# Filler matmuls on the tensor engine at the start, through the pipeline's first group and before the experts, and an earlier spread of the first keys on the pool engine

A Trainium2 kernel in raw Bass, reviewed for correctness before it was run.

## The reference

~~~python
import numpy as np
import jax
import jax.numpy as jnp
def _softmax(x, axis=-1):
    return jax.nn.softmax(x, axis=axis)
def _gelu(x):
    return jax.nn.gelu(x, approximate=True)
def _silu(x):
    return jax.nn.silu(x)
def _sigmoid(x):
    return jax.nn.sigmoid(x)
def _layernorm(x, axis=-1, eps=1e-05):
    m = jnp.mean(x, axis=axis, keepdims=True)
    v = jnp.var(x, axis=axis, keepdims=True)
    return (x - m) / jnp.sqrt(v + eps)
def _scatter_add(tgt, idx, src, axis=0):
    return tgt.at[idx].add(src)
def _segment_sum(src, seg, n):
    return jax.ops.segment_sum(src, seg, n)
kernel_name = 'mk_flamingo_gated_d1_seqx_r4_f23f47'
def setup_inputs(seed: int=0):
    np.random.seed(seed)
    _w = jnp.asarray
    def _rec_inputs():
        import jax
        import jax.numpy as jnp
        _rk = jax.random.key(seed)
        x = -0.0002928 + 1 * jax.random.normal(jax.random.fold_in(_rk, 1), (32, 112, 256), jnp.float32)
        _lenS = 112 - jax.random.randint(jax.random.fold_in(_rk, 7), (32,), 0, max(1, 112 // 4) + 1, jnp.int32)
        _lenS2 = 375 - jax.random.randint(jax.random.fold_in(_rk, 8), (32,), 0, max(1, 375 // 4) + 1, jnp.int32)
        _ctx_1024P = jax.random.normal(jax.random.fold_in(_rk, 11), (32, 16, 256), jnp.float32)
        _ctx_1024c = jax.random.dirichlet(jax.random.fold_in(_rk, 511), 0.3 * jnp.ones((16,), jnp.float32), (32, 375))
        _ctx_1024t = jnp.einsum('bsk,bkd->bsd', _ctx_1024c, _ctx_1024P)
        _ctx_1024t = _ctx_1024t * jax.lax.rsqrt(jnp.mean(jnp.square(_ctx_1024t)) + 1e-12) * 0.953939
        ctx_1024 = -1.39393e-06 + 0.999914 * (_ctx_1024t + 0.3 * jax.random.normal(jax.random.fold_in(_rk, 611), (32, 375, 256), jnp.float32))
        _g = jax.random.normal(jax.random.fold_in(_rk, 9001), (2, 1), jnp.float32)
        _g = jnp.sign(_g) * jnp.maximum(jnp.abs(_g), 1.0) + (_g == 0) * 1.0
        g_xattn = _g[0]
        g_ffn = _g[1]
        return (x, ctx_1024, g_xattn, g_ffn)
    x, ctx_1024, g_xattn, g_ffn = _rec_inputs()
    def _L0_xattn_setup():
        import jax, jax.numpy as jnp
        import numpy as np
        EMBED_DIM = 256
        NUM_HEADS = 16
        HEAD_DIM = EMBED_DIM // NUM_HEADS
        WINDOW = 128
        B, S_Q, S_K = (2, 512, 512)
        def apply_rope(x):
            Dh = x.shape[-1]
            half = Dh // 2
            pos = jnp.arange(x.shape[2], dtype=jnp.float32)
            inv_freq = 1.0 / 10000.0 ** (jnp.arange(0, half, dtype=jnp.float32) / half)
            ang = pos[:, None] * inv_freq[None, :]
            cos = jnp.cos(ang)[None, None, :, :].astype(x.dtype)
            sin = jnp.sin(ang)[None, None, :, :].astype(x.dtype)
            x1, x2 = (x[..., :half], x[..., half:])
            return jnp.concatenate([x1 * cos - x2 * sin, x1 * sin + x2 * cos], axis=-1)
        key = jax.random.key(seed)
        ks = jax.random.split(key, 11)
        scale = 1.0 / np.sqrt(EMBED_DIM)
        inp = {'query': jax.random.normal(ks[0], (B, S_Q, EMBED_DIM), jnp.float32), 'key': jax.random.normal(ks[1], (B, S_K, EMBED_DIM), jnp.float32), 'value': jax.random.normal(ks[2], (B, S_K, EMBED_DIM), jnp.float32), 'Wq': jax.random.normal(ks[3], (EMBED_DIM, EMBED_DIM), jnp.float32) * scale, 'bq': jnp.zeros((EMBED_DIM,), jnp.float32), 'Wk': jax.random.normal(ks[4], (EMBED_DIM, EMBED_DIM), jnp.float32) * scale, 'bk': jnp.zeros((EMBED_DIM,), jnp.float32), 'Wv': jax.random.normal(ks[5], (EMBED_DIM, EMBED_DIM), jnp.float32) * scale, 'bv': jnp.zeros((EMBED_DIM,), jnp.float32), 'Wo': jax.random.normal(ks[6], (EMBED_DIM, EMBED_DIM), jnp.float32) * scale, 'bo': jnp.zeros((EMBED_DIM,), jnp.float32)}
        return inp
    _L0_xattn_all = _L0_xattn_setup()
    _L0_xattn_in = {k: v for k, v in _L0_xattn_all.items() if k in ('Wq', 'bq', 'Wk', 'bk', 'Wv', 'bv', 'Wo', 'bo')}
    del _L0_xattn_all
    def _L0_ffn_setup():
        import jax, jax.numpy as jnp
        import numpy as np
        E, G, TOPK = (32, 16, 2)
        HID, INTER, A_INTER = (256, 512, 128)
        CAP_FACTOR = 1.25
        SCALE = 0.05
        def _stats(x):
            mean = x.mean(-1, keepdims=True)
            std = jnp.std(x, axis=-1, keepdims=True, ddof=1)
            mn = x.min(-1, keepdims=True)
            mx = x.max(-1, keepdims=True)
            l2 = jnp.linalg.norm(x, axis=-1, keepdims=True)
            sp = (jnp.abs(x) < 1e-06).astype(x.dtype).mean(-1, keepdims=True)
            return jnp.concatenate([mean, std, mn, mx, l2, sp], -1)
        key = jax.random.key(seed)
        ks = jax.random.split(key, 8)
        B, N = (4, 256)
        s = lambda k, shape, sc: jax.random.normal(k, shape, jnp.float32) * sc
        return {'x': jax.random.normal(ks[0], (B, N, HID), jnp.float32), 'r1_w': s(ks[1], (HID // 2, HID + 6), 0.02), 'r1_b': jnp.zeros((HID // 2,), jnp.float32), 'r2_w': s(ks[2], (E, HID // 2), 0.02), 'w_up': s(ks[3], (E, 2 * INTER, HID), 0.02), 'w_down': s(ks[4], (E, HID, INTER), 0.02), 'a_up': s(ks[5], (G, 2 * A_INTER, HID), 0.02), 'a_down': s(ks[6], (G, HID, A_INTER), 0.02)}
    _L0_ffn_all = _L0_ffn_setup()
    _L0_ffn_in = {k: v for k, v in _L0_ffn_all.items() if k in ('r1_w', 'r1_b', 'r2_w', 'w_up', 'w_down', 'a_up', 'a_down')}
    del _L0_ffn_all
    return {'x': x, 'ctx_1024': ctx_1024, 'g_xattn': g_xattn, 'g_ffn': g_ffn, 'L0_xattn_Wq': _L0_xattn_in['Wq'], 'L0_xattn_bq': _L0_xattn_in['bq'], 'L0_xattn_Wk': _L0_xattn_in['Wk'], 'L0_xattn_bk': _L0_xattn_in['bk'], 'L0_xattn_Wv': _L0_xattn_in['Wv'], 'L0_xattn_bv': _L0_xattn_in['bv'], 'L0_xattn_Wo': _L0_xattn_in['Wo'], 'L0_xattn_bo': _L0_xattn_in['bo'], 'L0_ffn_r1_w': _L0_ffn_in['r1_w'], 'L0_ffn_r1_b': _L0_ffn_in['r1_b'], 'L0_ffn_r2_w': _L0_ffn_in['r2_w'], 'L0_ffn_w_up': _L0_ffn_in['w_up'], 'L0_ffn_w_down': _L0_ffn_in['w_down'], 'L0_ffn_a_up': _L0_ffn_in['a_up'], 'L0_ffn_a_down': _L0_ffn_in['a_down']}
def reference(x, ctx_1024, g_xattn, g_ffn, L0_xattn_Wq, L0_xattn_bq, L0_xattn_Wk, L0_xattn_bk, L0_xattn_Wv, L0_xattn_bv, L0_xattn_Wo, L0_xattn_bo, L0_ffn_r1_w, L0_ffn_r1_b, L0_ffn_r2_w, L0_ffn_w_up, L0_ffn_w_down, L0_ffn_a_up, L0_ffn_a_down):
    import jax
    import jax.numpy as jnp
    def _L0_xattn_ref(query, key, value, Wq, bq, Wk, bk, Wv, bv, Wo, bo):
        import jax, jax.numpy as jnp
        import numpy as np
        EMBED_DIM = 256
        NUM_HEADS = 16
        HEAD_DIM = EMBED_DIM // NUM_HEADS
        WINDOW = 128
        B, S_Q, S_K = (2, 512, 512)
        def apply_rope(x):
            Dh = x.shape[-1]
            half = Dh // 2
            pos = jnp.arange(x.shape[2], dtype=jnp.float32)
            inv_freq = 1.0 / 10000.0 ** (jnp.arange(0, half, dtype=jnp.float32) / half)
            ang = pos[:, None] * inv_freq[None, :]
            cos = jnp.cos(ang)[None, None, :, :].astype(x.dtype)
            sin = jnp.sin(ang)[None, None, :, :].astype(x.dtype)
            x1, x2 = (x[..., :half], x[..., half:])
            return jnp.concatenate([x1 * cos - x2 * sin, x1 * sin + x2 * cos], axis=-1)
        Bq, Sq, D = query.shape
        Sk = key.shape[1]
        H, Dh = (NUM_HEADS, HEAD_DIM)
        def proj(x, W, b):
            return (x @ W.T + b).reshape(x.shape[0], x.shape[1], H, Dh).transpose(0, 2, 1, 3)
        q = apply_rope(proj(query, Wq, bq))
        k = apply_rope(proj(key, Wk, bk))
        v = proj(value, Wv, bv)
        q = q * Dh ** (-0.5)
        scores = jnp.einsum('bhqd,bhkd->bhqk', q, k)
        q_idx = jnp.arange(Sq)[:, None]
        kv_idx = jnp.arange(Sk)[None, :]
        rel = kv_idx - q_idx
        mask = (rel > 0) | (rel < -WINDOW)
        mask4 = mask[None, None, :, :]
        neg = jnp.finfo(scores.dtype).min
        scores = jnp.where(mask4, neg, scores)
        probs = jax.nn.softmax(scores, axis=-1)
        all_masked = jnp.all(mask4, axis=-1, keepdims=True)
        probs = jnp.where(all_masked, jnp.zeros((), probs.dtype), probs)
        out = jnp.einsum('bhqk,bhkd->bhqd', probs, v)
        out = out.transpose(0, 2, 1, 3).reshape(Bq, Sq, D)
        return out @ Wo.T + bo
    def _L0_ffn_ref(x, r1_w, r1_b, r2_w, w_up, w_down, a_up, a_down):
        import jax, jax.numpy as jnp
        import numpy as np
        E, G, TOPK = (32, 16, 2)
        HID, INTER, A_INTER = (256, 512, 128)
        CAP_FACTOR = 1.25
        SCALE = 0.05
        def _stats(x):
            mean = x.mean(-1, keepdims=True)
            std = jnp.std(x, axis=-1, keepdims=True, ddof=1)
            mn = x.min(-1, keepdims=True)
            mx = x.max(-1, keepdims=True)
            l2 = jnp.linalg.norm(x, axis=-1, keepdims=True)
            sp = (jnp.abs(x) < 1e-06).astype(x.dtype).mean(-1, keepdims=True)
            return jnp.concatenate([mean, std, mn, mx, l2, sp], -1)
        B, N, C = x.shape
        xf = x.reshape(-1, C)
        T = xf.shape[0]
        cap = int(CAP_FACTOR * T / E)
        ri = jnp.concatenate([xf, _stats(xf)], -1)
        h = jax.nn.gelu(ri @ r1_w.T + r1_b, approximate=False)
        probs = jax.nn.softmax(h @ r2_w.T, -1)
        topp, topi = jax.lax.top_k(probs, TOPK)
        wnorm = topp / topp.sum(-1, keepdims=True)
        eids = jnp.arange(E)
        hit = topi[..., None] == eids
        routed = hit.any(1)
        Wc = jnp.where(hit, wnorm[..., None], 0.0).sum(1)
        score = jnp.where(routed, probs, -jnp.inf)
        idx = jnp.argsort(-score, axis=0)[:cap].T
        valid = jnp.take_along_axis(routed.T, idx, 1)
        w = jnp.take_along_axis(Wc.T, idx, 1) * valid
        xe = xf[idx]
        up = jnp.einsum('eci,eji->ecj', xe, w_up)
        gate, upv = jnp.split(up, 2, axis=-1)
        hact = jax.nn.silu(gate) * upv
        ye = jnp.einsum('ecj,eoj->eco', hact, w_down)
        out = jnp.zeros((T, C), xf.dtype).at[idx.reshape(-1)].add((w[..., None] * ye).reshape(-1, C))
        Wmask = jnp.zeros((T, E), xf.dtype).at[idx, eids[:, None]].add(w)
        gw = SCALE * Wmask.reshape(T, G, E // G).sum(-1)
        aup = jnp.einsum('tc,gjc->tgj', xf, a_up)
        ag, av = jnp.split(aup, 2, axis=-1)
        ah = jax.nn.silu(ag) * av
        ay = jnp.einsum('tgj,goj->tgo', ah, a_down)
        out = out + jnp.einsum('tg,tgo->to', gw, ay)
        return out.reshape(B, N, C)
    x = x + jnp.tanh(g_xattn[0]) * _L0_xattn_ref(_layernorm(x, axis=-1), ctx_1024, ctx_1024, L0_xattn_Wq, L0_xattn_bq, L0_xattn_Wk, L0_xattn_bk, L0_xattn_Wv, L0_xattn_bv, L0_xattn_Wo, L0_xattn_bo)
    x = x + jnp.tanh(g_ffn[0]) * _L0_ffn_ref(_layernorm(x, axis=-1), L0_ffn_r1_w, L0_ffn_r1_b, L0_ffn_r2_w, L0_ffn_w_up, L0_ffn_w_down, L0_ffn_a_up, L0_ffn_a_down)
    return x
_drawn_inputs = setup_inputs
def setup_inputs(seed=0):
    import zlib
    import numpy as np
    out = dict(_drawn_inputs(seed))
    spreads = {'L0_xattn_bq': (0.0, 0.451),
     'L0_xattn_bk': (0.0, 0.8),
     'L0_xattn_bv': (0.0, 0.1),
     'L0_xattn_bo': (0.0, 0.1),
     'L0_ffn_r1_b': (0.0, 0.8)}
    factors = {'L0_ffn_r1_w': 6.894,
     'L0_ffn_r2_w': 6.897,
     'L0_ffn_w_up': 6.885,
     'L0_ffn_w_down': 6.885,
     'L0_ffn_a_up': 8.0,
     'L0_ffn_a_down': 8.0}
    for name, (base, spread) in spreads.items():
        noise = np.random.default_rng([zlib.crc32(name.encode()), seed]).standard_normal(out[name].shape)
        drawn = base * np.exp(spread * noise) if base else spread * noise
        out[name] = jnp.asarray(drawn.astype(out[name].dtype))
    for name, factor in factors.items():
        out[name] = (out[name] * factor).astype(out[name].dtype)
    return out
~~~

## The kernel before

This version passed the check below.

Parts that the change does not touch are left out, as marked.

~~~python
from contextlib import ExitStack
import numpy as np
import concourse.bass as bass
from concourse import mybir
F32 = mybir.dt.float32
BF16 = mybir.dt.bfloat16
I32 = mybir.dt.int32
ALU = mybir.AluOpType
ACT = mybir.ActivationFunctionType
X = mybir.AxisListType.X
NB, T, C = 32, 112, 256
NH, DH = 16, 16
WINDOW = 128
assert T <= WINDOW
GB = 4
NG = NB // GB
NT = GB * T
HU = 4
NU = NH // HU
GU = GB * NU
VE = DH + 1
NE, NGRP, INTER, AINTER = 32, 16, 512, 128
HID = 128
NST = 6
TOKENS = NB * T
CAP = int(1.25 * TOKENS / NE)
HC = CAP // 2
ROW = C + NE + 1
BIG = float(1 << 20)
NCH, CHB = 4, NB // 4
DIGITS, DBITS, ROUNDS, CANDS = 3, 10, 5, 3
ABOVE = float(2 << DBITS)
KE = INTER // 128
KD = KE + 1
WE_COLS = 2 * 2 * INTER + KE * C
WA_COLS = 2 * 2 * AINTER + C
SCALE = 0.05
TAB = {}
_at = 0
for _name, _n in (("ident", 128), ("cos", T), ("sin", T), ("causal", T), ("lower", T), ("rev", NE),
                  ("slot0", NE), ("parity", 2), ("chunk", 128)):
    TAB[_name] = slice(_at, _at + _n)
    _at += _n
TAB_COLS = _at
def table():
    t = np.zeros((128, TAB_COLS), np.float32)
    t[:, TAB["ident"]] = np.eye(128)
    half = DH // 2
    freq = (1.0 / 10000.0 ** (np.arange(half, dtype=np.float32) / half)).astype(np.float32)
    ang = np.arange(T, dtype=np.float32)[None, :] * freq[:, None]
    row = np.arange(128)
    t[:, TAB["cos"]] = np.cos(ang)[row % half]
    t[:, TAB["sin"]] = np.sin(ang)[row % half] * np.where(row % DH < half, -1.0, 1.0)[:, None]
    q = np.arange(T)
    t[:T, TAB["causal"]] = np.where(q[None, :] > q[:, None], -1e30, 0.0)
    t[:T, TAB["lower"]] = q[:, None] < q[None, :]
    t[:, TAB["rev"]] = NE - np.arange(NE)
    t[:, TAB["slot0"]] = CAP * np.arange(NE) + BIG
    t[:, TAB["parity"]] = (row[:, None] // DH) % 2 == np.arange(2)[None, :]
    t[:, TAB["chunk"]] = (row[:, None] % NE) == (row[None, :] % NE)
    return t
def search_table():
# ... lines 63 to 74 left out
def wait(eng, sem, value):
    if not (isinstance(value, int) and value <= 0):
        eng.wait_ge(sem, value)
class Plain:
# ... lines 79 to 97 left out
FRONT = [(0, "K", 0), (2, "K", 1), (3, "V", 0), (5, "X", 0), (6, "X", 1), (7, "Q", 0), (8, "Q", 1), (13, "V", 1)]
OUT = sorted([(NU * b + 8, "A", b) for b in range(GB)] + [(NU * b + 9, "O", b) for b in range(GB)])
ROUTE = [(GU + 10, "T", 0), (GU + 11, "T", 1), (GU + 14, "S", 0), (GU + 15, "H", 0)]
KINDS = (FRONT, OUT, ROUTE)
FIRST = (0, 0, 1)
STEPS = GU
TURN, WEIGH, ATT = 2, 3, 3
ROTATE = (1, 5, 8, 10)
LN1_STATS, LN1_APPLY = 0, 3
GELU, GELU_TAIL, SHIFTED = 0, 5, (5, 7)
LOGITS = {2: (0,), 3: (1,), 4: (2, 3), 6: (4, 5)}
CHOOSE = {9: (0, 1), 10: (2,), 11: (3,), 12: (4, 5), 13: (6,), 14: (7,), 15: (8, 9)}
LN2_APPLY, XF_STATS = 7, {9: ("mean",), 11: ("zeros0",), 12: ("zeros1",), 13: ("min", "max")}
def at_step(s, lag, front, own, prev):
    found = []
    for kind, items in enumerate(KINDS):
# ... lines 114 to 122 left out
    return found
def unit_at(s, lag, own, prev):
    u = s - lag
    return [(0, u)] if u >= 0 and own and u < GU else [(1, u + GU)] if u < 0 and prev else []
BS, BT, BO, BM = (0, 1), (2, 3), 4, (5, 6, 7)
POOL_LINKS, DVE_LINKS = 22, 38
# ... lines 129 to 135 left out
def program(nc, d, ctx):
    def sb(name, shape, dt=F32):
        return ctx.enter_context(nc.sbuf_tensor(name, shape, dt))
    def sem(name):
        return ctx.enter_context(nc.semaphore(name))
# ... lines 141 to 148 left out
    banks = [ctx.enter_context(nc.psum_tensor(f"bank{i}", [128, 512], F32)) for i in range(8)]
    ARENA = 25440
# ... lines 151 to 204 left out
    sc_flat = sc.rearrange("p j c e -> p (j c e)")
    col = [take(T, [NB]) for _ in range(8)]
    assert used[0] <= free_early
    w2 = take(T, [NB, NE])
    se = take(128, [CHB * T])
    F16 = mybir.dt.float16
# ... lines 211 to 221 left out
    thd, thr, cgt = take(NE, [NE]), take(T, [NE]), take(T, [NE])
    ge = take(T, [2, NE, NB], BF16)
    inc = take(T, [2, NE, NB], BF16)
    fresh = take(T, [2, NE, NB], BF16)
    lowb, onesb = take(T, [T], BF16), take(T, [T], BF16)
    ones = take(128, [T])
    dest = take(T, [2, NB], I32)
    used[0] = 0
    xr = [take(HC, [2, ROW]) for _ in range(4)]
# ... lines 231 to 240 left out
    s_fo = sem("filling_out")
    s_setup, s_gate = sem("vector_setup"), sem("gates_ready")
    s_xin = sem("x_in")
    s_ctx = [sem("ctx_in0"), sem("ctx_in1")]
# ... lines 245 to 258 left out
    x_rows = d["x"].rearrange("(n p) c -> p n c", p=T)
    o_rows = d["out"][0:TOKENS, :].rearrange("(n p) c -> p n c", p=T)
    block = ctx.enter_context(nc.Block())
    plain = Plain(sem("waits_carried"))
    GV = {}
    for s, per in ((s_mv1, 1), (s_rs1, 1), (s_xn, 1), (s_xb, 1), (s_xnt, 2), (s_proj, 4), (s_rot, 4),
                   (s_rope, 4), (s_kz, 4 * GB), (s_v, 2), (s_s, GU), (s_mx, GU), (s_exp, GU), (s_ptr, GU),
                   (s_pte[0], GU // 2), (s_pte[1], GU // 2), (s_pv, GU), (s_att, GB),
                   (s_attt, GB), (s_x1, GB), (s_ln2, 1), (s_ln2a, 1), (s_mean, 1), (s_rs2, 1), (s_mv3, 1), (s_st, 1),
                   (s_xft, 3), (s_xout, 16), (s_xfc, 16)):
        GV[s] = per * NG
    GV[s_xfc] += 1
    for kind in range(3):
        GV[s_m[kind]] = NG * len(KINDS[kind])
        GV[s_mf[kind]] = FIRST[kind] + NG * len(KINDS[kind])
    def attention_done(eng):
        for s, v in GV.items():
            eng.wait_ge(s, v)
    def groups(eng_fori, body, chain=None, per_trip=0):
        body(-1, 1, True, False, False)
        body(0, 0, True, True, False)
        with eng_fori(0, (NG - 2) // 2) as i:
            if chain:
                chain.enter(i, per_trip)
            body(2 * i + 1, 1, True, True, True, i + 2)
            body(2 * i + 2, 0, True, True, True, i + 2)
            if chain:
                chain.leave((NG - 2) // 2)
        body(NG - 1, 1, False, True, True)
        body(NG, 0, False, False, True)
    w_sem = [sem("experts_in0"), sem("experts_in1")]
    s_pair = sem("pair_done")
    s_xs, s_xr = sem("rows_dispatched"), [sem(f"xr_in{i}") for i in range(4)]
    s_added = sem("rows_added")
    def load_pair(p, slot):
        for j in range(2):
            nc.sync.dma_start(we[slot][j][:], d["w_experts"][2 * p + j]).then_inc(w_sem[slot], 16)
        nc.sync.dma_start(wa[slot][:], d["w_adapters"][p]).then_inc(w_sem[slot], 16)
    s_h, s_lg, s_sub, s_e = sem("gelu_ready"), sem("logits_ready"), sem("logits_shifted"), sem("exp_of_logits")
    s_dig, s_ones, s_scr, s_set = sem("digits_in"), sem("ones_ready"), sem("scores_by_token"), sem("scores_turned")
    s_cnt, s_tot, s_thd, s_thr = sem("chunk_counts"), sem("totals"), sem("thresholds"), sem("thresholds_spread")
    s_ge, s_inc, s_slot, s_dest = sem("compared"), sem("prefix_ready"), sem("slots_counted"), sem("destinations")
    s_cand, s_cmp = sem("candidates"), sem("scores_to_compare")
    EARLY = (NG - 2) * GB
    LATE = slice(EARLY, NB)
    def gelu(g):
        h = hpre[:, g * NT:(g + 1) * NT]
        nc.scalar.activation(h, h, ACT.Gelu).then_inc(s_h, 1)
    def routing_scalar(act):
        def shifted_exp(rows, count):
            act.wait_ge(s_sub, count)
            nc.scalar.activation(w0[:, rows, :], w0[:, rows, :], ACT.Exp).then_inc(s_e, 1)
        attention_done(act)
        gelu(NG - 1)
        shifted_exp(LATE, 3)
        act.wait_ge(s_set, 1)
        nc.scalar.copy(se[:, 0:GB * T], banks[2][:, 0:GB * T])
        nc.scalar.copy(se[:, GB * T:], banks[3][:, 0:GB * T]).then_inc(s_set, 1)
        for k in range(DIGITS):
            with nc.scalar.Fori(0, ROUNDS) as r:
                act.wait_ge(s_cand, (ROUNDS + 1) * k + r + 1)
                nc.scalar.activation(junk[2], live[k], ACT.Sign, bias=cand[:, 3:4],
                                     accum_out=cnt[:, 2:3]).then_inc(s_cnt, 1)
    def logits(pe, rows, bank, start=0):
        for b in range(rows.start, rows.stop):
            pe.wait_ge(s_h, b // GB + 1)
            at = start + (b - rows.start) * NE
            last = nc.tensor.matmul(banks[bank][0:T, at:at + NE], hpre[:, b * T:(b + 1) * T], r2t[:],
                                    start=True, stop=True)
        last.then_inc(s_lg, 1)
    def routing_tensor(pe):
        attention_done(pe)
        logits(pe, LATE, BS[0])
        pe.wait_ge(s_scr, 1)
        for j in range(CHB):
            last = nc.tensor.transpose(banks[2 + j // GB][:, (j % GB) * T:(j % GB + 1) * T],
                                       sc_flat[:, j * 128:(j + 1) * 128], ident[0:T, 0:T])
        last.then_inc(s_set, 1)
        with nc.tensor.Fori(0, DIGITS * ROUNDS) as r:
            pe.wait_ge(s_cnt, 2 * r + 2)
            nc.tensor.matmul(banks[4][:, 0:CANDS], tab[:, TAB["chunk"]], cnt, start=True, stop=True).then_inc(s_tot, 1)
        pe.wait_ge(s_thd, 1)
        nc.tensor.matmul(banks[5][0:T, 0:NE], ones[0:NE], thd, start=True, stop=True).then_inc(s_thr, 1)
        part_of = lambda a, w, q: a[:, w, :, q * 16:(q + 1) * 16].rearrange("p e b -> p b e")
        pe.wait_ge(s_ge, 1)
        pe.wait_ge(s_inc, 1)
        for w in range(2):
            for q in range(2):
                out = banks[2 * w + q][0:T, :]
                nc.tensor.matmul(out, lowb, part_of(ge, w, q), start=True, stop=False)
                nc.tensor.matmul(out, onesb, part_of(inc, w, q), start=False, stop=True)
        nc.tensor.matmul(banks[6][0:T, 0:NE], onesb, inc[:, 0, :, NB - 1], start=True, stop=True).then_inc(s_slot, 1)
    over_b = lambda a, n: a.unsqueeze(1).to_broadcast([T, n, NE])
    over_e = lambda a: a.unsqueeze(2).to_broadcast([T, a.shape[1], NE])
# ... lines 353 to 359 left out
    def choose(dve, link, rows, part, count):
        n = rows.stop - rows.start
        c = [a[:, rows] for a in col]
        p, u, v = (a[:, rows, :] for a in (prb, w0, w1))
        rev = over_b(tab[0:T, TAB["rev"]], n)
        values, top, hit = (p, c[4], h1[:, rows, :]) if part < 5 else (u, c[5], h2[:, rows, :])
        if part == 0:
# ... lines 367 to 397 left out
    def routing_vector(dve, link):
        attention_done(dve)
        nc.vector.memset(ones, 1.0).then_inc(s_ones, 1)
        nc.vector.memset(onesb, 1.0).then_inc(s_ones, 1)
        nc.vector.tensor_scalar(lowb, tab[0:T, TAB["lower"]], -1.0, None, ALU.add).then_inc(s_ones, 1)
        link(nc.vector.memset(fresh, 1.0))
        link(nc.vector.memset(fresh[:, :, :, 0], 0.0))
# ... lines 405 to 498 left out
    LAST = NE - 4
    def experts_sync(sp):
        def load_rows(e, slot):
            nc.sync.dma_start(xr[slot], d["slots"][e]).then_inc(s_xr[slot], 16)
        sp.wait_ge(s_xs, 16 * 2 * NB)
        for e in range(4):
            load_rows(e, e)
# ... lines 506 to 512 left out
    def experts_pool(pool, link):
# ... lines 514 to 523 left out
        for b in range(NB):
            if b % CHB == 0:
                pool.wait_ge(s_dest, b // CHB + 1)
            for k in range(2):
                nc.gpsimd.indirect_dma_start(slots, bass.IndirectOffsetOnAxis(ap=dest[:, k, b:b + 1], axis=0),
                                             xf_all[:, b, :], None, bounds_check=NE * CAP - 1,
                                             oob_is_err=False).then_inc(s_xs, 16)
        def expert(e, j):
            pool.wait_ge(s_yr, e + 1)
# ... lines 533 to 568 left out
    def experts_vector(dve, link):
# ... lines 570 to 576 left out
        def expert(e, j, first):
            for k in range(KD):
                if k == 1 and not first:
                    turned(e - 1, (j - 1) % 4)
                n, m = KD * e + k, KD * j + k
# ... lines 582 to 599 left out
    def experts_tensor(pe):
        def turn_rows(e, j, loads):
            pe.wait_ge(s_xr[j], 16 * loads)
            wait(pe, s_xet, e)
            for c in range(2):
                for h in range(2):
                    last = nc.tensor.transpose(banks[4][:, c * CAP + h * HC:c * CAP + (h + 1) * HC],
                                               xr[j][:, h, c * 128:(c + 1) * 128], ident[0:HC, 0:HC])
            last.then_inc(s_xrt, 1)
        def up(e, j, k):
# ... lines 610 to 612 left out
            for part in range(2):
                for c in range(2):
                    col0 = c * 2 * width + part * width + at
                    last = nc.tensor.matmul(banks[m % 4][:, part * CAP:(part + 1) * CAP], w[:, col0:col0 + 128],
                                            xet[j % 2][:, c, :], start=(c == 0), stop=(c == 1))
            last.then_inc(s_up, 1)
        def down(e, j, k):
# ... lines 620 to 623 left out
            for o in range(2):
                last = nc.tensor.matmul(banks[5 + o][:, 0:CAP], w[:, col0 + o * 128:col0 + (o + 1) * 128],
                                        hh[j % 2][:, k, :], start=(k == 0), stop=(k == KD - 1))
            if k == KD - 1:
                last.then_inc(s_yt, 1)
        def turn_back(e, j):
            pe.wait_ge(s_yts, e + 1)
            wait(pe, s_yr, e)
            for h in range(2):
                for o in range(2):
                    last = nc.tensor.transpose(banks[7][0:HC, h * C + o * 128:h * C + (o + 1) * 128],
                                               yt[j % 2][:, o, h * HC:(h + 1) * HC], ident)
            last.then_inc(s_yw, 1)
        def four(i, loads, first, last_four):
            for j in range(4):
                e = 4 * i + j
                if j % 2 == 0:
                    pe.wait_ge(w_sem[j // 2], 48 * loads)
                pe.wait_ge(s_xet, e + 1)
                for k in range(KD):
                    up(e, j, k)
                    if k == 0 and not (first and j == 0):
                        turn_back(e - 1, (j - 1) % 4)
                    if k >= 2:
                        down(e, j, k - 2)
                if j < 3:
                    turn_rows(e + 1, j + 1, loads)
                elif not last_four:
                    turn_rows(e + 1, 0, loads + 1)
                down(e, j, KD - 2)
                down(e, j, KD - 1)
                if j % 2 == 1:
                    pe.wait_ge(s_yt, e + 1)
                    pe.sem_inc(s_pair, 1)
        turn_rows(0, 0, 1)
        four(0, 1, True, False)
        with nc.tensor.Fori(1, NE // 4 - 1) as i:
            four(i, i + 1, False, False)
        four(NE // 4 - 1, NE // 4, False, True)
        turn_back(NE - 1, 3)
    @block.sync
    def _(sp):
        nc.sync.dma_start(ctxt[0], d["ctx"][0]).then_inc(s_ctx[0], 16)
        nc.sync.dma_start(wk, d["wk"]).then_inc(s_first, 16)
        nc.sync.dma_start(gates[:, 0:2], d["gates"].partition_broadcast(128)).then_inc(s_gl, 16)
        nc.sync.dma_start(bqk, d["bqk"]).then_inc(s_first, 16)
        nc.sync.dma_start(xin, x_rows[:, 0:GB, :]).then_inc(s_xin, 16)
        nc.sync.dma_start(tab[:], d["table"]).then_inc(s_tab, 16)
        nc.sync.dma_start(gbo, d["bo"].partition_broadcast(T)).then_inc(s_first, 16)
        nc.sync.dma_start(bvb, d["bv"].partition_broadcast(T)).then_inc(s_const, 16)
        for dst, name in ((wv, "wv"), (wq, "wq"), (wo, "wo"), (r1t, "r1t"), (r1s, "r1s"), (r1b, "r1b"),
                          (r2t[:], "r2t")):
            nc.sync.dma_start(dst, d[name]).then_inc(s_const, 16)
        def fill_slots():
            sp.wait_ge(s_filled, 2)
            with nc.sync.Fori(0, NE) as e:
                nc.sync.dma_start(d["slots"][e], fill).then_inc(s_fo, 16)
            nc.sync.dma_start(d["out"][TOKENS:TOKENS + CAP, :].rearrange("(s p) c -> p s c", p=HC),
                              zero).then_inc(s_fo, 16)
        def group(g, par, front, own, prev, _=1):
            if front and own:
                wait(sp, s_v, 2 * g)
                plain(sp)
                wait(sp, s_proj, 4 * g)
                plain(sp)
# ... lines 689 to 693 left out
                nc.sync.dma_start(xin, x_rows[:, bass.ds(GB * (g + 1), GB), :]).then_inc(s_xin, 16)
                if not prev:
                    fill_slots()
                    load_pair(0, 0)
            if prev:
                wait(sp, s_x1, GB * g)
                plain(sp)
                nc.sync.dma_start(o_rows[:, bass.ds(GB * (g - 1), GB), :], x1[1 - par]).then_inc(s_xout, 16)
            if prev:
                wait(sp, s_ln2a, g)
                plain(sp)
# ... lines 705 to 712 left out
    def _(pool):
        link = Chain(pool, s_pool)
        link(nc.gpsimd.memset(hpre[0:HC, 0:2 * ROW + 2 * C], 0.0))
        nc.gpsimd.iota(fill[:, :, ROW - 1].bitcast(I32), pattern=[[HC, 2]], base=TOKENS,
                       channel_multiplier=1).then_inc(s_filled, 1)
        nc.gpsimd.iota(xf_all[:, :, ROW - 1].bitcast(I32), pattern=[[T, NB]], base=0,
                       channel_multiplier=1).then_inc(s_filled, 1)
        nc.gpsimd.memset(half_pow[:, 0:4], -0.5)
# ... lines 721 to 733 left out
        def rope(n, par, z):
            wait(pool, s_rot, 4 * n + z + 1)
            link(nc.gpsimd.tensor_tensor(prot[z % 2].rearrange("p (b t) -> p b t", b=GB),
                                         prot[z % 2].rearrange("p (b t) -> p b t", b=GB),
                                         tab[:, TAB["sin"]].unsqueeze(1).to_broadcast([128, GB, T]), ALU.mult))
            if z < 2:
                wait(pool, s_kz, 4 * GB * (n - 1))
# ... lines 741 to 744 left out
            signal(pool, nc.gpsimd.tensor_tensor(dst, pcos[z % 2], prot[z % 2], ALU.add), s_rope, 4 * n + z + 1)
        def spread(n, par, b):
            if b == 0:
                wait(pool, s_rope, 4 * n + 2)
            wait(pool, s_s, GU * n + NU * (b - 1))
            for r in range(4):
                rows = slice(32 * r, 32 * r + 32)
                signal(pool, nc.gpsimd.tensor_tensor(
                    kz[b % 2][rows, :, 2 * r:2 * r + 2, :],
                    kt[par][rows, :, b * T:(b + 1) * T].unsqueeze(2).to_broadcast([32, 2, 2, T]),
                    tab[rows, TAB["parity"]].unsqueeze(1).unsqueeze(3).to_broadcast([32, 2, 2, T]),
                    ALU.mult), s_kz, 4 * (GB * n + b) + r + 1)
        def ln2_rstd(r):
            wait(pool, s_ln2, r + 1)
            plain(pool)
            link(nc.gpsimd.tensor_scalar(tmp4, mv2[:, :, 1], 1e-5, None, ALU.add))
            signal(pool, nc.gpsimd.tensor_tensor(rs2, tmp4, half_pow[:, 0:4], ALU.pow), s_rs2, r + 1)
        def router_stats(r):
            wait(pool, s_mean, r + 1)
            plain(pool)
            link(nc.gpsimd.tensor_scalar(tmp4, mv3[:, :, 1], float(C) / (C - 1), None, ALU.mult))
            link(nc.gpsimd.tensor_tensor(st[:, :, 1], tmp4, half_pow[:, 4:8], ALU.pow))
            link(nc.gpsimd.tensor_tensor(tmp4, mv3[:, :, 0], mv3[:, :, 0], ALU.mult))
            link(nc.gpsimd.tensor_tensor(tmp4, tmp4, mv3[:, :, 1], ALU.add), plain)
            link(nc.gpsimd.tensor_scalar(tmp4, tmp4, float(C), None, ALU.mult))
            signal(pool, nc.gpsimd.tensor_tensor(st[:, :, 4], tmp4, half_pow[:, 4:8], ALU.pow), s_st, r + 1)
        def group(g, par, front, own, prev, _=1):
            if own:
                spread(g, par, 1)
            if front:
                ln1_rstd(g + 1)
                rope(g + 1, 1 - par, 0)
            if own:
                spread(g, par, 2)
            if front:
                rope(g + 1, 1 - par, 1)
            if prev:
                ln2_rstd(g - 1)
            if front:
                rope(g + 1, 1 - par, 2)
            if own:
                spread(g, par, 3)
            if prev:
                router_stats(g - 1)
            if front:
                rope(g + 1, 1 - par, 3)
                if not own:
                    spread(g + 1, 1 - par, 0)
                add_bias(g + 1, 1 - par)
                if own:
                    spread(g + 1, 1 - par, 0)
        for i in range(2):
            nc.gpsimd.memset(kz[i], 0.0).then_inc(s_zeros, 1)
        pool.wait_ge(s_zeros, 2)
        pool.wait_ge(s_tab, 16)
        groups(nc.gpsimd.Fori, group, link, POOL_LINKS)
        experts_pool(pool, link)
    @block.scalar
    def _(act):
        act.wait_ge(s_gl, 16)
        nc.scalar.activation(gates[:, 0:2], gates[:, 0:2], ACT.Tanh).then_inc(s_gate, 1)
        act.wait_ge(s_gate, 3)
        def item(q, par, kind, what, j, n):
            src = banks[BM[kind]]
            wait(act, s_m[kind], len(KINDS[kind]) * q + n + 1)
            if what == "X":
                if j == 0:
                    wait(act, s_proj, 4 * q)
                nc.scalar.copy(xnt[:, :, 2 * j * T:2 * (j + 1) * T],
                               src[:, 0:4 * T].rearrange("p (c t) -> p c t", c=2)).then_inc(s_xnt, 1)
                act.wait_ge(s_xnt, 2 * q + j + 1)
                act.sem_inc(s_mf[kind], 1)
            elif what in "KQ":
                z = j + (2 if what == "Q" else 0)
                wait(act, s_rot, 4 * q + z - 1)
                nc.scalar.activation(proj[z % 2], src[:, 0:NT], ACT.Identity, bias=bqk[:, z:z + 1],
                                     scale=1.0 if z < 2 else DH ** -0.5).then_inc(s_proj, 1)
                act.wait_ge(s_proj, 4 * q + z + 1)
# ... lines 823 to 828 left out
            elif what == "S":
                nc.scalar.copy(stt, src[0:NST, 0:NT]).then_inc(s_xft, 1)
                act.wait_ge(s_xft, 3 * q + 3)
                act.sem_inc(s_mf[kind], 1)
# ... lines 833 to 837 left out
            elif what == "H":
                act.wait_ge(s_fo, 16 * (NE + 1))
                nc.scalar.activation(hpre[:, bass.ds(q * NT, NT)], src[:, 0:NT], ACT.Identity,
                                     bias=r1b[:, 0:1]).then_inc(s_mf[kind], 1)
        def group(g, par, front, own, prev, _=1):
            for s in range(STEPS):
                for back, u in unit_at(s, TURN, own, prev):
                    if u % 2 == 1:
                        wait(act, s_ptr, GU * (g - back) + u + 1)
# ... lines 847 to 849 left out
                if own:
                    wait(act, s_mx, GU * g + s + 1)
                    wait(act, s_ptr, GU * g + s - 1)
                    for j in range(HU):
                        last = nc.scalar.activation(pr[s % 2][:, j, :], banks[BS[s % 2]][0:T, j * T:(j + 1) * T],
                                                    ACT.Exp, bias=nmx[s % 2][:, j:j + 1])
                    last.then_inc(s_exp, 1)
                for kind, back, what, j, n in at_step(s, 0, front, own, prev):
                    if what not in "VO":
                        item(g - back, (par + back) % 2, kind, what, j, n)
                if own and not front and s == GELU:
                    act.wait_ge(s_mf[2], FIRST[2] + len(ROUTE) * EARLY // GB)
                    for early in range(EARLY // GB):
                        gelu(early)
                if own and not front and s == SHIFTED[-1] + 1:
                    act.wait_ge(s_sub, 2)
                    nc.scalar.activation(w0[:, 0:EARLY, :], w0[:, 0:EARLY, :], ACT.Exp).then_inc(s_e, 1)
                if not own and not front and s == GELU_TAIL:
                    act.wait_ge(s_mf[2], FIRST[2] + len(ROUTE) * (NG - 1))
                    gelu(NG - 2)
# ... lines 870 to 873 left out
    def _(dve):
        link = Chain(dve, s_dve)
        for par in range(2):
            nc.vector.memset(vx[par], 1.0).then_inc(s_setup, 1)
        dve.wait_ge(s_tab, 16)
        nc.vector.tensor_copy(identb, tab[0:T, TAB["ident"]][:, 0:T]).then_inc(s_setup, 1)
        nc.vector.tensor_copy(causalb, tab[0:T, TAB["causal"]]).then_inc(s_setup, 1)
        dve.wait_ge(s_setup, 4)
        dve.wait_ge(s_gate, 1)
        dve.wait_ge(s_first, 16 * 3)
        nc.vector.tensor_scalar(gates[:, 2:3], gates[:, 1:2], 0.5, None, ALU.mult).then_inc(s_setup, 1)
        nc.vector.tensor_scalar(gbo, gbo, gates[0:T, 0:1], None, ALU.mult).then_inc(s_gate, 1)
        nc.vector.tensor_scalar(bqk[:, 2:4], bqk[:, 2:4], DH ** -0.5, None, ALU.mult).then_inc(s_gate, 1)
# ... lines 887 to 948 left out
        def xf_stats(r, part):
# ... lines 950 to 963 left out
            else:
# ... lines 965 to 972 left out
                if part == "zeros1":
                    link(nc.vector.tensor_scalar(st[:, :, 5], st[:, :, 5], 1.0 / C, None, ALU.mult))
        def group(g, par, front, own, prev, _=1):
            for s in range(STEPS):
                for back, u in unit_at(s, WEIGH + ATT + 1, own, prev):
# ... lines 978 to 984 left out
                if own:
                    wait(dve, s_s, GU * g + s + 1)
                    nc.vector.tensor_reduce(nmx[s % 2], banks[BS[s % 2]][0:T, 0:HU * T].rearrange(
                        "p (h k) -> p h k", h=HU), X, ALU.max, negate=True).then_inc(s_mx, 1)
                for back, u in unit_at(s, TURN, own, prev):
                    if u % 2 == 0:
# ... lines 991 to 1023 left out
    def _(pe):
        def item(q, par, loads, kind, what, j, n):
            out = banks[BM[kind]]
            wait(pe, s_mf[kind], FIRST[kind] + len(KINDS[kind]) * q + n)
            if what in "XT":
# ... lines 1029 to 1033 left out
                for c in range(2):
                    for h in range(2):
                        last = nc.tensor.transpose(out[:, (2 * c + h) * T:(2 * c + h + 1) * T],
                                                   rows[:, 2 * j + h, c * 128:(c + 1) * 128], ident[0:T, 0:T])
            elif what in "KQ":
# ... lines 1039 to 1043 left out
                for c in range(2):
                    last = nc.tensor.matmul(out[:, 0:NT], w[:, c, j * 128:(j + 1) * 128], src[:, c, :],
                                            start=(c == 0), stop=(c == 1))
            elif what == "A":
                wait(pe, s_att, GB * q + j + 1)
                for c in range(2):
                    last = nc.tensor.transpose(out[:, c * T:(c + 1) * T], att[:, c * 128:(c + 1) * 128],
                                               ident[0:T, 0:T])
            elif what == "O":
                wait(pe, s_attt, GB * q + j + 1)
                for c in range(2):
                    last = nc.tensor.matmul(out[0:T, 0:C], attt[:, c, :], wo[:, c, :],
                                            start=(c == 0), stop=(c == 1))
            elif what == "V":
                pe.wait_ge(s_ctx[par], 16 * loads)
                for h in range(2):
                    for c in range(2):
                        last = nc.tensor.matmul(out[0:T, h * C:(h + 1) * C],
                                                ctxt[par][:, c, (2 * j + h) * T:(2 * j + h + 1) * T], wv[:, c, :],
                                                start=(c == 0), stop=(c == 1))
            elif what == "S":
                wait(pe, s_st, q + 1)
                wait(pe, s_mv3, q + 1)
                for b in range(GB):
                    last = nc.tensor.transpose(out[0:NST, b * T:(b + 1) * T], st[:, b, :], ident[0:T, 0:T])
            elif what == "H":
                wait(pe, s_xft, 3 * (q + 1))
                for c in range(2):
                    nc.tensor.matmul(out[:, 0:NT], r1t[:, c, :], xft[:, c, :], start=(c == 0), stop=False)
                last = nc.tensor.matmul(out[:, 0:NT], r1s, stt, start=False, stop=True)
            last.then_inc(s_m[kind], 1)
        def scores(g, par, s):
            b, k = s // NU, s % NU
            out = banks[BS[s % 2]][0:T, 0:HU * T]
            if s == 0:
                wait(pe, s_rope, 4 * (g + 1))
            if k == 0:
                wait(pe, s_kz, 4 * (GB * g + b + 1))
            nc.tensor.matmul(out, identb, causalb.unsqueeze(1).to_broadcast([T, HU, T]), start=True, stop=False)
            t, h = divmod(HU * k, 8)
            nc.tensor.matmul(out, qt[par][:, t, b * T:(b + 1) * T], kz[b % 2][:, t, h:h + HU, :],
                             start=False, stop=True).then_inc(s_s, 1)
        def turn(q, u):
            wait(pe, s_exp, GU * q + u + 1)
            wait(pe, s_pte[u % 2], GU // 2 * q + u // 2)
            for j in range(HU):
                last = nc.tensor.transpose(banks[BT[u % 2]][0:T, j * T:(j + 1) * T], pr[u % 2][:, j, :],
                                           ident[0:T, 0:T])
            last.then_inc(s_ptr, 1)
        def weigh(q, par, u):
            b, k = u // NU, u % NU
            if u == 0:
                wait(pe, s_v, 2 * (q + 1))
            if k == 0:
                wait(pe, s_att, GB * q + b)
            wait(pe, s_pte[u % 2], GU // 2 * q + u // 2 + 1)
            for j in range(HU):
                h = HU * k + j
                last = nc.tensor.matmul(banks[BO][0:T, h * VE:(h + 1) * VE], prt[u % 2][:, j, :],
                                        vx[par][:, b, h, :], start=True, stop=True)
            last.then_inc(s_pv, 1)
        def group(g, par, front, own, prev, loads=1):
            for s in range(STEPS):
                for back, u in unit_at(s, TURN, own, prev):
                    turn(g - back, u)
                if own:
                    scores(g, par, s)
                for kind, back, what, j, n in at_step(s, 0, front, own, prev):
                    if what == "V" and j == 0 and not own:
                        pe.wait_ge(s_const, 16 * 8)
                        pe.wait_ge(s_tab, 16)
                        pe.wait_ge(s_setup, 4)
                    item(g - back, (par + back) % 2, loads, kind, what, j, n)
                for back, u in unit_at(s, WEIGH, own, prev):
                    weigh(g - back, (par + back) % 2, u)
                for early in LOGITS.get(s, ()) if own and not front else ():
                    if early == 0:
                        pe.wait_ge(s_mf[0], len(FRONT) * NG)
                    if early == GB:
                        pe.wait_ge(s_sub, 1)
                    logits(pe, slice(early * GB, (early + 1) * GB), BM[0], early % GB * GB * NE)
        pe.wait_ge(s_first, 16 * 3)
        pe.sem_inc(s_mf[2], FIRST[2])
        groups(nc.tensor.Fori, group)
        routing_tensor(pe)
        experts_tensor(pe)
def kernel(**inputs):
    import concourse.bacc as bacc
    from concourse.bass_utils import run_bass_kernel_spmd
    a = {n: np.asarray(v) for n, v in inputs.items()}
    halves = lambda w: np.ascontiguousarray(w.T.reshape(2, 128, -1).transpose(1, 0, 2))
    up = a["L0_ffn_w_up"].transpose(0, 2, 1).reshape(NE, 2, 128, 2 * INTER).transpose(0, 2, 1, 3).reshape(NE, 128, -1)
    down = a["L0_ffn_w_down"].transpose(0, 2, 1).reshape(NE, KE, 128, C).transpose(0, 2, 1, 3).reshape(NE, 128, -1)
    aup = a["L0_ffn_a_up"].transpose(0, 2, 1).reshape(NGRP, 2, 128, 2 * AINTER).transpose(0, 2, 1, 3)
    adown = a["L0_ffn_a_down"].transpose(0, 2, 1)
    r1 = a["L0_ffn_r1_w"]
    ctx_t = a["ctx_1024"][:, :T].transpose(2, 0, 1).reshape(2, 128, NG, NT).transpose(2, 1, 0, 3)
    arrays = {
        "x": a["x"].reshape(TOKENS, C),
        "ctx": ctx_t,
        "table": table(),
        "search": search_table(),
        "wq": halves(a["L0_xattn_Wq"]), "wk": halves(a["L0_xattn_Wk"]),
        "wv": halves(a["L0_xattn_Wv"]), "wo": halves(a["L0_xattn_Wo"]),
        "bqk": np.concatenate([a["L0_xattn_bk"].reshape(2, 128), a["L0_xattn_bq"].reshape(2, 128)]).T,
        "bv": a["L0_xattn_bv"], "bo": a["L0_xattn_bo"],
        "gates": np.concatenate([a["g_xattn"], a["g_ffn"]]),
        "r1t": halves(r1[:, :C]), "r1s": r1[:, C:].T, "r1b": a["L0_ffn_r1_b"].reshape(HID, 1),
        "r2t": a["L0_ffn_r2_w"].T,
        "w_experts": np.concatenate([up, down], axis=2),
        "w_adapters": np.concatenate([aup.reshape(NGRP, 128, -1), adown], axis=2),
    }
    arrays = {f"{n}_in": np.ascontiguousarray(v) for n, v in arrays.items()}
    nc = bacc.Bacc("TRN2", target_bir_lowering=False, num_devices=1)
    d = {n[:-3]: nc.dram_tensor(n, v.shape, mybir.dt.from_np(v.dtype), kind="ExternalInput").ap()
         for n, v in arrays.items()}
    d["out"] = nc.dram_tensor("rows_out", (TOKENS + CAP, C), F32, kind="ExternalOutput").ap()
    slots = nc.dram_tensor("slots", (NE * CAP, ROW), F32).ap()
# ... lines 1162 to 1164 left out
    r = run_bass_kernel_spmd(nc, [arrays], core_ids=[0])
    return r.results[0]["rows_out"][:TOKENS].reshape(NB, T, C)
~~~

## The change

The change keeps the PE array busy during stretches where it used to idle, so that its clock is already up when real matmuls arrive. Filler matmuls go to `banks[BS[0]]`, which holds nothing live at those times. They read `vx[1]`, which is still all ones, during start-up and `tab` before the experts. On the pool engine the first batch's keys are spread into `kz[0]` as soon as both K tiles are rotated, rather than after the Q tiles, so that the first scores can start earlier.

~~~diff
--- before.py
+++ after.py
@@ -28,8 +28,9 @@
 ROW = C + NE + 1
 BIG = float(1 << 20)
 NCH, CHB = 4, NB // 4
 DIGITS, DBITS, ROUNDS, CANDS = 3, 10, 5, 3
+WARM = 12
 ABOVE = float(2 << DBITS)
 KE = INTER // 128
 KD = KE + 1
 WE_COLS = 2 * 2 * INTER + KE * C
@@ -285,8 +286,11 @@
             if chain:
                 chain.leave((NG - 2) // 2)
         body(NG - 1, 1, False, True, True)
         body(NG, 0, False, False, True)
+    def keep_warm(times, data):
+        for _ in range(times):
+            nc.tensor.matmul(banks[BS[0]][0:T, 0:NT], data[:, 0:T], data[:, 0:NT], start=True, stop=True)
     w_sem = [sem("experts_in0"), sem("experts_in1")]
     s_pair = sem("pair_done")
     s_xs, s_xr = sem("rows_dispatched"), [sem(f"xr_in{i}") for i in range(4)]
     s_added = sem("rows_added")
@@ -654,8 +658,10 @@
                 down(e, j, KD - 1)
                 if j % 2 == 1:
                     pe.wait_ge(s_yt, e + 1)
                     pe.sem_inc(s_pair, 1)
+        pe.wait_ge(s_xs, 16 * 2 * NB)
+        keep_warm(WARM // 4, tab)
         turn_rows(0, 0, 1)
         four(0, 1, True, False)
         with nc.tensor.Fori(1, NE // 4 - 1) as i:
             four(i, i + 1, False, False)
@@ -777,8 +783,10 @@
             if own:
                 spread(g, par, 2)
             if front:
                 rope(g + 1, 1 - par, 1)
+                if not own:
+                    spread(g + 1, 1 - par, 0)
             if prev:
                 ln2_rstd(g - 1)
             if front:
                 rope(g + 1, 1 - par, 2)
@@ -787,10 +795,8 @@
             if prev:
                 router_stats(g - 1)
             if front:
                 rope(g + 1, 1 - par, 3)
-                if not own:
-                    spread(g + 1, 1 - par, 0)
                 add_bias(g + 1, 1 - par)
                 if own:
                     spread(g + 1, 1 - par, 0)
         for i in range(2):
@@ -1113,16 +1119,21 @@
                         pe.wait_ge(s_const, 16 * 8)
                         pe.wait_ge(s_tab, 16)
                         pe.wait_ge(s_setup, 4)
                     item(g - back, (par + back) % 2, loads, kind, what, j, n)
+                    if not own and not prev:
+                        keep_warm(3, ones_like)
                 for back, u in unit_at(s, WEIGH, own, prev):
                     weigh(g - back, (par + back) % 2, u)
                 for early in LOGITS.get(s, ()) if own and not front else ():
                     if early == 0:
                         pe.wait_ge(s_mf[0], len(FRONT) * NG)
                     if early == GB:
                         pe.wait_ge(s_sub, 1)
                     logits(pe, slice(early * GB, (early + 1) * GB), BM[0], early % GB * GB * NE)
+        pe.wait_ge(s_setup, 2)
+        ones_like = vx[1].rearrange("p b h e -> p (b h e)")[:, 0:NT].bitcast(BF16)
+        keep_warm(WARM, ones_like)
         pe.wait_ge(s_first, 16 * 3)
         pe.sem_inc(s_mf[2], FIRST[2])
         groups(nc.tensor.Fori, group)
         routing_tensor(pe)
~~~

## The check

The check is the build for the chip, then a run in the instruction-level simulator with its race detector on. The run must end, and the outputs must be finite and agree with the reference within bounds. The ways it can end:

A. it passes
B. a data race: two accesses to the same memory (SBUF, PSUM or DRAM) that nothing orders, a PSUM bank conflict among them
C. a semaphore race: a wait that different increments can meet, or an increment or clear that is not ordered with a wait and can change what the wait sees
D. deadlock or hang: instructions wait on each other for ever, whether the build finds the cycle, the simulator stops, or the run times out
E. NaN or inf turns up in an output or on the way
F. wrong values: finite, but they differ from the reference by more than the check allows
G. a read of memory that was never written or still holds another tile's data, or an access out of bounds
H. the build refuses the kernel: no space, an operand or instruction that the hardware rules do not allow, or a check of the builder such as low-precision accumulation
I. the chip stops the program with an error

## The review, before the run

**PSUM bank 0 at start-up and in group -1.** `keep_warm` writes `banks[0][0:112, 0:448]`. The guard `if not own and not prev` holds only for `body(-1, 1, True, False, False)`. The call for `NG` has `prev=True`, and every loop trip has `own=True`. In group -1 the front items use `BM = (5, 6, 7)`, and no engine touches `BS` until `scores(0, 0, 0)`. That write comes from the same PE queue and has `start=True`. DVE reads bank 0 only after `s_s`. The count is 12 + 8·3 = 36 fillers, all before the first score.

**PSUM bank 0 before the experts.** This is the riskiest reuse, because routing leaves slot counts in banks 0 to 3 for DVE. PE now runs `pe.wait_ge(s_xs, 16 * 2 * NB)`, which is 1024. The pool loop issues exactly 64 scatters of 16 each, so the wait needs all of them. The scatters sit behind `pool.wait_ge(s_dest, b // CHB + 1)`, up to 4, and the destinations are what DVE computes from those banks. DVE's reads are therefore ordered before the filler through `s_dest` and `s_xs`. The DVE lines are hidden, but a read of the counts after the last destination would have no use.

The next writer of bank 0 is `up(0, 0, 0)`, on PE and later in order, with its own `start=(c == 0)`. The wait adds no cycle: `turn_rows(0, 0, 1)` already needs `s_xr[0]`, which SP raises only after the same `s_xs` value.

**`vx[1]` as filler data.** DVE's first two instructions are the memsets that raise `s_setup` to 1 and 2, and PE waits for 2. The third and fourth increments come later on the same in-order DVE queue. The kernel already relies on such in-order counts, for example `s_mx` and `s_s`, where the producer may run one unit ahead.

Group -1 fills parity 0 (`1 - par` = 0). The first real write to `vx[1]` belongs to group 1. It follows V matmuls that PE issues after every filler, and the Trainium skill's page "TensorE: Matmul & The Clock Gate" says matmuls complete in program order. The read is closed on both sides.

**Shapes and dtypes.** One `vx` row holds 4·16·17 = 1088 elements, so `[:, 0:NT]` with 448 is inside. If `vx` is fp32, the bf16 view has 896 columns of 0 and 1; if it is bf16, 448 ones. Both serve `0:T` and `0:NT`. The operands are K=112, M=112, N=448, below one bank's 512 columns. A size-changing `bitcast` is the only builder question; the arena's `take(..., BF16)` suggests that such views already exist.

`tab` has 128 + 4·112 + 32 + 32 + 2 + 128 = 770 columns, all loaded by DMA. Columns 0:448 include causal entries of -1e30. With the identity as stationary operand the output equals those entries, finite and never read. `tab` is still live then, since `ident` serves the expert transposes.

**Closure.** `ones_like` is assigned before `groups(nc.tensor.Fori, group)` runs `group`, so the name is bound.

**The moved `spread(0, 0, 0)`.** It waits for `s_rope` at 4·0 + 2 = 2, which pool itself has raised after `rope(0, 0, 0)` and `rope(0, 0, 1)`. Those two produce both K tiles that `spread` reads. Its `s_s` wait value is negative and is skipped. `kz[0]` is zeroed behind `s_zeros`, and the parity columns are behind `s_tab`.

It raises `s_kz` to 1 through 4 as before, and group 0 continues at 5. `rope` for z = 2 and 3 needs nothing from it. `spread` uses `signal`, not `link`, and the move is outside the loop, so `POOL_LINKS` per trip is unchanged.

**Numerics.** No real operand changes, and each real accumulation group in bank 0 begins with `start=True`, so filler sums cannot leak into it.

The place that deserves the least trust is the reuse of bank 0 before the experts, because the DVE code that drains it is not shown.

A 88%, B 4%, C 2%, D 1%, E 1%, F 1%, G 1%, H 2%, I 0%.

Forecast: A

## The result

The version passed the check.

## An earlier try

An earlier version of this change produced NaN or inf:

~~~text
NonfiniteError: tab has 280 nan elements, 0.5580357142857143%
~~~

From that version to this one:

~~~diff
--- before.py
+++ after.py
@@ -282,19 +282,18 @@
             if chain:
                 chain.enter(i, per_trip)
             body(2 * i + 1, 1, True, True, True, i + 2)
             body(2 * i + 2, 0, True, True, True, i + 2)
             if chain:
                 chain.leave((NG - 2) // 2)
         body(NG - 1, 1, False, True, True)
         body(NG, 0, False, False, True)
     def keep_warm(times, data):
-        data = data[0:T, 0:NT].bitcast(BF16)
         for _ in range(times):
             nc.tensor.matmul(banks[BS[0]][0:T, 0:NT], data[:, 0:T], data[:, 0:NT], start=True, stop=True)
     w_sem = [sem("experts_in0"), sem("experts_in1")]
     s_pair = sem("pair_done")
     s_xs, s_xr = sem("rows_dispatched"), [sem(f"xr_in{i}") for i in range(4)]
     s_added = sem("rows_added")
     def load_pair(p, slot):
         for j in range(2):
             nc.sync.dma_start(we[slot][j][:], d["w_experts"][2 * p + j]).then_inc(w_sem[slot], 16)
@@ -655,19 +654,19 @@
                     turn_rows(e + 1, j + 1, loads)
                 elif not last_four:
                     turn_rows(e + 1, 0, loads + 1)
                 down(e, j, KD - 2)
                 down(e, j, KD - 1)
                 if j % 2 == 1:
                     pe.wait_ge(s_yt, e + 1)
                     pe.sem_inc(s_pair, 1)
         pe.wait_ge(s_xs, 16 * 2 * NB)
-        keep_warm(WARM, tab)
+        keep_warm(WARM // 4, tab)
         turn_rows(0, 0, 1)
         four(0, 1, True, False)
         with nc.tensor.Fori(1, NE // 4 - 1) as i:
             four(i, i + 1, False, False)
         four(NE // 4 - 1, NE // 4, False, True)
         turn_back(NE - 1, 3)
     @block.sync
     def _(sp):
         nc.sync.dma_start(ctxt[0], d["ctx"][0]).then_inc(s_ctx[0], 16)
@@ -1116,29 +1115,30 @@
                 if own:
                     scores(g, par, s)
                 for kind, back, what, j, n in at_step(s, 0, front, own, prev):
                     if what == "V" and j == 0 and not own:
                         pe.wait_ge(s_const, 16 * 8)
                         pe.wait_ge(s_tab, 16)
                         pe.wait_ge(s_setup, 4)
                     item(g - back, (par + back) % 2, loads, kind, what, j, n)
                     if not own and not prev:
-                        keep_warm(3, vx[1].rearrange("p b h e -> p (b h e)"))
+                        keep_warm(3, ones_like)
                 for back, u in unit_at(s, WEIGH, own, prev):
                     weigh(g - back, (par + back) % 2, u)
                 for early in LOGITS.get(s, ()) if own and not front else ():
                     if early == 0:
                         pe.wait_ge(s_mf[0], len(FRONT) * NG)
                     if early == GB:
                         pe.wait_ge(s_sub, 1)
                     logits(pe, slice(early * GB, (early + 1) * GB), BM[0], early % GB * GB * NE)
         pe.wait_ge(s_setup, 2)
-        keep_warm(WARM, vx[1].rearrange("p b h e -> p (b h e)"))
+        ones_like = vx[1].rearrange("p b h e -> p (b h e)")[:, 0:NT].bitcast(BF16)
+        keep_warm(WARM, ones_like)
         pe.wait_ge(s_first, 16 * 3)
         pe.sem_inc(s_mf[2], FIRST[2])
         groups(nc.tensor.Fori, group)
         routing_tensor(pe)
         experts_tensor(pe)
 def kernel(**inputs):
     import concourse.bacc as bacc
     from concourse.bass_utils import run_bass_kernel_spmd
     a = {n: np.asarray(v) for n, v in inputs.items()}
~~~

## Which parts matter

Each of these was run through the same check:

- the change without its part at lines 658 to 658 (from `turn_rows(0, 0, 1)`) of the kernel before: passed the check
- the change without its part at lines 1117 to 1125 (from `for back, u in unit_at(s, WEIGH, own, prev):`) of the kernel before: passed the check

## Why

The pass rests on several orderings and one choice of operand type. The earlier try decides the last of these.

**Operand data before the experts.** The earlier `keep_warm` began with `data = data[0:T, 0:NT].bitcast(BF16)`, and it was also called with `tab`. The error counts 280 NaN elements as 0.558%, so the whole is 50176 = 112 · 448. That is exactly the bf16 view `data[:, 0:NT]`.

448 bf16 columns cover 224 fp32 columns of `tab`: the identity in 0 to 127 and the first 96 cosine columns. A bf16 view takes the low half of each fp32 word as a number of its own. A cosine just under 1 has a low half such as 0xFFFF, whose exponent bits are all ones, which is a NaN. The cosine rows repeat every 8 partitions. 112 partitions hold 14 repeats, and 280 / 14 = 20 bad words per repeat.

The new version passes `tab` as fp32. Columns 0 to 447 are then finite: identity, cosine, sine and 96 causal columns down to -1e30. The stationary operand is the identity's first 112 columns, so every output is one table entry or zero.

Among the fillers a bf16 view now exists only for `vx[1]`. It holds ones, because `nc.vector.memset(vx[par], 1.0).then_inc(s_setup, 1)` runs twice before PE passes `pe.wait_ge(s_setup, 2)`. An fp32 one is 0x3F800000, whose halves are the bf16 values 1 and 0, so the reinterpretation is harmless for this data. Without the wait the filler could read memory never written.

**Bank 0 before the experts.** `routing_tensor` leaves prefix counts in banks 0 to 3, and PE would reach the filler at once. `pe.wait_ge(s_xs, 16 * 2 * NB)` asks for 1024, and the pool issues 32 · 2 scatters of 16, so all must have landed. They stand behind `pool.wait_ge(s_dest, b // CHB + 1)`. In the old code the next write to bank 0 came only after `turn_rows` had waited for `s_xr[0]`, which SP raises after the same count. The filler comes before that wait, so it needs its own; dropping it would let PE overwrite bank 0 with nothing ordering that against its reader (not run). The change without this filler part also passed.

**Bank 0 at the start.** The guard `if not own and not prev` limits the fillers inside `group` to `body(-1, 1, True, False, False)`; the other `WARM` fillers come before it in PE's program. The visible first use of bank 0 after them is `scores`, later in the same PE program and with `start=True`. The change without the part at lines 1117 to 1125 passed too.

**The moved spread.** In group -1 the call is `spread(0, 0, 0)`, which waits for `s_rope` at 2. Pool itself raises that after `rope` for z = 0 and z = 1, both earlier in its program. Placed one rope earlier, pool would wait for its own later signal and hang (not run). `s_kz` still goes from 0 to 4 there, and the move is outside the loop, so `POOL_LINKS` per trip does not change.

**Not settled.** The DVE lines that drain bank 0 and raise `s_dest` are left out of the print, as are those that refill `vx[1]`. The passing run with the race detector on covers them. No run shown has the moved spread by itself, or leaves it out.

## On a chip

The pass says nothing of whether the fillers raise the PE clock: the Trainium skill's page "TensorE: Matmul & The Clock Gate" ties that to a free-running activity window of about 3.4 µs, and no timing is shown. The same PSUM bank 0 ordering would have to hold on silicon; it rests on the semaphores in the code and on PE's program order.

## The review in hindsight

The forecast was right. Two steps decided it. One traced the reuse of bank 0 through `s_dest`, the 64 scatters and `s_xs` at 1024. The other checked what each filler reads: "the output equals those entries, finite and never read" for `tab`, and halves of 0 and 1 for the bf16 view of `vx[1]`. That second check matters most in the light of the earlier try, which failed because `tab` went through the bf16 view.

One gap: the review gives "K=112, M=112, N=448" beside the `vx` view and gives no K for `tab`. `keep_warm` no longer cuts the partitions, and `nc.tensor.matmul(banks[BS[0]][0:T, 0:NT], data[:, 0:T], data[:, 0:NT], start=True, stop=True)` takes all 128 partitions of `tab`. This does no harm, since rows 112 to 127 of the identity's first 112 columns are zero and the table is finite there.

The review put the least trust in the ordering of bank 0. That was fair, since the DVE code is not shown. At that same call the earlier try failed over operand contents instead, so the check of the data was needed as well.

## What to carry to other kernels

When a matmul is added only to keep an engine busy, check its operands as strictly as real ones: a discarded result does not excuse a NaN input. Reinterpreting fp32 data as bf16 turns low mantissa bits into values, so look at the low half of each word: that of 1.0 is zero, while those of a general table can be NaN. When a write is placed ahead of a wait that used to protect a PSUM bank, give it a wait of its own and count the increments that meet it.
